# A change to a kernel

A Trainium2 kernel in raw Bass for eight cores. Each change is traced through the code before it is run; then its result is given, and at the end why.

## The inputs

From the reference program:

~~~python
kernel_name = 'mk_conv_attn_hybrid_d4_conv_nchw256_r4_e91ed0'
~~~

The reference program's inputs, by name, type and shape, before any split over the cores:

~~~text
x: float32 [4, 64, 32, 32]
L0_conv_ln1_w: float32 [2, 64]
L0_conv_ln1_b: float32 [2, 64]
L0_conv_in_proj_w: float32 [2, 256, 64]
L0_conv_conv_w: float32 [2, 128, 1, 3, 3]
L0_conv_conv_b: float32 [2, 128]
L0_conv_x_proj_w: float32 [2, 4, 36, 128]
L0_conv_dt_proj_w: float32 [2, 4, 128, 4]
L0_conv_dt_proj_b: float32 [2, 4, 128]
L0_conv_A_log: float32 [2, 512, 16]
L0_conv_Ds: float32 [2, 512]
L0_conv_out_norm_w: float32 [2, 128]
L0_conv_out_norm_b: float32 [2, 128]
L0_conv_out_proj_w: float32 [2, 64, 128]
L1_conv_w_reduce: float32 [16, 64]
L1_conv_b_reduce: float32 [16]
L1_conv_w_span: float32 [144, 16]
L1_conv_b_span: float32 [144]
L2_attn_Wh: float32 [64, 16]
L2_attn_bh: float32 [16]
L2_attn_Wl: float32 [64, 16]
L2_attn_bl: float32 [16]
L2_attn_Wg: float32 [64, 64]
L2_attn_bg: float32 [64]
L2_ffn_Wr: float32 [64, 8]
L2_ffn_br: float32 [8]
L2_ffn_ln_g: float32 [8, 64]
L2_ffn_ln_b: float32 [8, 64]
L2_ffn_W1: float32 [8, 64, 256]
L2_ffn_b1: float32 [8, 256]
L2_ffn_W2: float32 [8, 256, 64]
L2_ffn_b2: float32 [8, 64]
L3_attn_Wq: float32 [64, 32]
L3_attn_Wv: float32 [64, 32]
L3_attn_Vw: float32 [32]
L3_ffn_gate_w: float32 [16, 64]
L3_ffn_lattice_weights: float32 [16, 64, 64]
L3_ffn_out_w: float32 [64, 64]
L3_ffn_out_b: float32 [64]
L3_ffn_ln_g: float32 [64]
L3_ffn_ln_b: float32 [64]
~~~

## The kernel

This version passes the check below. Parts that the changes do not touch are left out, as marked.

~~~python
from contextlib import ExitStack
import concourse.bass as bass
from concourse import mybir
F32 = mybir.dt.float32
BF16 = mybir.dt.bfloat16
F32R = mybir.dt.float32r
ACT = mybir.ActivationFunctionType
ALU = mybir.AluOpType
AX = mybir.AxisListType
CORES, B, C, HW = 8, 4, 64, 32
SHARERS = CORES // B
L = HW * HW
HALF = L // 2
RUN = 4
MINE = HALF // SHARERS
PADW = HW + 2
LAYERS, DI, NS, KD, R = 2, 128, 16, 4, 4
DH = DI // 2
MS = NS // 2
PAIRS = KD * MS
UNITS = 2 * PAIRS
ORDER = (0, 2, 1, 3)
TAPS, PE_TAPS, ACT_TAPS = 9, 3, 3
# ... lines 24 to 27 left out
TB = L // 128
# ... lines 29 to 33 left out
SKIP_PAIRS = (8, 10)
BLOCKS = (1, 3, 2, 0)
LOADS = PAIRS
TURNED = tuple(range(0, PAIRS, 2))
def nth_unit(n):
    pair, dh = divmod(n, 2)
    t, j = divmod(pair, PAIRS)
    return t * PAIRS + j // 2 * 2 + dh + 1
# ... lines 42 to 47 stand in the diff
        out[name] = (at, rows, cols, row0)
        at += cols
    return out, at
ENTRY, ENTRY_COLS = columns([
    ("in_x", 128, DI, 0), ("in_z", 128, DI, 0), ("dt_down", R, KD * DI, 0), ("dt_up", R, KD * DI, 0),
# ... lines 53 to 75 left out
        self.sem, self.per = sem, per
    def at(self, turn=0, j=None):
        return turn * self.per + (self.per if j is None else j)
def program(nc, x, entry_w, layer_w, shared_w, pick_w, select_w, out):
    ctx = ExitStack()
    with ctx:
        def sb(name, shape, dt=F32):
            return ctx.enter_context(nc.sbuf_tensor(name, shape, dt))
        def pb(name):
            return ctx.enter_context(nc.psum_tensor(name, [128, L], F32))
        def flag(name, per=1):
            return Flag(ctx.enter_context(nc.semaphore(name)), per)
        EW = [sb(f"entry_weights_{i}", [128, ENTRY_COLS]) for i in range(LAYERS)]
        LW = [sb(f"layer_weights_{i}", [128, LAYER_COLS]) for i in range(LAYERS)]
# ... lines 90 to 96 stand in the diff
            at, rows, cols, row0 = (ENTRY if name in ENTRY else LAYER)[name]
            table = (EW if name in ENTRY else LW)[layer]
            return table[row0:row0 + rows, at + a:at + (cols if n is None else a + n)]
        def sw(name, a=0, n=None):
            at, rows, cols, row0 = SHARED[name]
            return SW[row0:row0 + rows, at + a:at + (cols if n is None else a + n)]
        xs = sb("xs", [C, L])
# ... lines 104 to 110 left out
        parts = sb("parts", [128, 2, L], F32R)
        W_dt = sb("W_dt", [DI, LAYERS, KD * DI])
        soft, delta = sb("soft", [DI, 4, L]), sb("delta", [DI, KD, L])
        lqhk = sb("lqhk", [128, 2, L])
        step_low, step_high = lqhk, delta
        du_high, du_low = soft[:, 0:2, :], soft[:, 2:4, :]
# ... lines 117 to 129 left out
        du_turned = padded[:, 1:1 + HW, 1:1 + HW]
# ... lines 131 to 141 left out
        own = slice(0, C), slice(C, 128)
# ... lines 143 to 170 left out
        P_y, P_b, P_c, P_m = pb("P_y"), pb("P_b"), pb("P_c"), pb("P_m")
# ... lines 172 to 182 left out
        def turned_part(b, q):
            at = b * 128 + q * DH
            return turned_drive[:, :, at:at + DH].rearrange("p h (r c) -> p h r c", c=HW)
        def du_block(b):
            rows = 128 // HW
            return du_turned[:, b * rows:(b + 1) * rows].rearrange("p (h r) c -> p h r c", h=2)
        def image(ap):
            return ap.rearrange("p (a b) -> p a b", b=HW)
# ... lines 191 to 219 left out
        act_tap, pool_tap = flag("act_tap", 2 * ACT_TAPS), flag("pool_tap", 2 * (ACT_TAPS - 1))
        conv_mm, u_ready, col_ready = flag("conv_mm", 2), flag("u_ready", 2), flag("col_ready")
        pick_out = flag("pick_out")
        proj_mm, part_row, part_col = flag("proj_mm", 2), flag("part_row"), flag("part_col")
# ... lines 224 to 231 stand in the diff
        du_mm, du_act, du_half = flag("du_mm", KD + 1), flag("du_act", KD), flag("du_half")
        scaled, scaled_half, drive_turned = flag("scaled", PAIRS // 2), flag("scaled_half"), flag("drive_turned", PAIRS)
        c_mm, slot_in = flag("c_mm", PAIRS // 2), [flag(f"slot_in_{i}") for i in range(3)]
# ... lines 235 to 240 stand in the diff
            t, i = divmod(load, LOADS)
            pair = t * PAIRS + (i - 1 if i % 2 else i + 1)
            return (pool_multiplied.sem, nth_pair(pair)) if i % 2 else (drive_out.sem, nth_unit(2 * pair + 1))
        y_out = flag("y_out", 3)
# ... lines 245 to 300 left out
        def _(sp):
            sp.dma_start(xs[:], x).then_inc(x_in.sem, 16)
            sp.dma_start(SW[:, 0:SCAN_COLS], shared_w[:, 0:SCAN_COLS]).then_inc(early_in.sem, 16)
            sp.dma_start(EW[0][:], entry_w[0]).then_inc(layer_in[0].sem, 16)
            sp.dma_start(LW[0][:], layer_w[0]).then_inc(layer_in[0].sem, 16)
            sp.dma_start(pick_in, pick_w).then_inc(pick_arrived.sem, 16)
            sp.dma_start(EW[1][:], entry_w[1]).then_inc(layer_in[1].sem, 16)
            sp.dma_start(LW[1][:], layer_w[1]).then_inc(layer_in[1].sem, 16)
            sp.dma_start(pick[:], select_w).then_inc(late_in.sem, 16)
            sp.dma_start(SW[:, SCAN_COLS:], shared_w[:, SCAN_COLS:]).then_inc(late_in.sem, 16)
            lower, upper = slice(0, DH), slice(DH, DI)
# ... lines 312 to 319 stand in the diff
                    if i % 16 == 0:
                        sp.wait_ge(bc_written.sem, bc_written.at(t, 16 * (i // 16 + 1)))
                    if load >= 3:
                        sp.wait_ge(*used(load - 3))
                    for q, rows in enumerate((lower, upper)):
                        row = bc_store[t, kk // 2, 2 * NS * (i % 2) + NS * (kk % 2) + q * MS + m, :]
                        sp.dma_start(slots[load % 3][rows], row.unsqueeze(0).broadcast_to([DH, L])).then_inc(
                            slot_in[load % 3].sem, 16)
                def spread_steps(kk):
                    g, i = t * KD + kk, kk % 2
                    sp.wait_ge(delta_out.sem, delta_out.at(t, kk + 2))
                    if g >= 2:
                        sp.wait_ge(exp_out.sem, (g - 1) * 2 * MS)
                    for rows in (lower, upper):
# ... lines 334 to 356 stand in the diff
                for i in range(4, LOADS):
                    load_rows(i)
                    kk = i // 8
                    if i % 8 == 7 and kk + 1 < KD:
                        spread_steps(kk + 1)
                    if i % 8 == 0:
                        spread_du(kk)
# ... lines 364 to 366 left out
            sp.wait_ge(y_ready.sem, y_ready.at())
            sp.dma_start(out, result[:]).then_inc(stored.sem, 16)
            sp.wait_ge(stored.sem, 16)
        @block.gpsimd
        def _(pool):
            nc.gpsimd.memset(zeros[:], 0.0).then_inc(cleared.sem, 1)
            nc.gpsimd.memset(padded[:], 0.0).then_inc(cleared.sem, 1)
            for t in range(LAYERS):
# ... lines 375 to 381 left out
                def delta_u(kk):
                    g = t * KD + kk
                    pool.wait_ge(delta_out.sem, delta_out.at(t, kk + 2))
                    if g >= 2:
                        pool.wait_ge(drive_out.sem, (g - 1) * MS)
                    nc.gpsimd.tensor_tensor(du_high[:, kk % 2, :], delta[:, kk, :], (u_row if kk < 2 else u_col)[:],
# ... lines 388 to 399 stand in the diff
                                                slots[load % 3], ALU.mult).then_inc(drive_out.sem, 1)
                def times_c(j):
                    pair, load = t * PAIRS + j, t * LOADS + j + 1
                    pool.wait_ge(*landed(load))
                    for dh in range(2):
# ... lines 405 to 411 stand in the diff
                        delta_u(kk + 1)
                    times_c(j)
                    if j + 3 < PAIRS:
                        drives(j + 3)
            pool.wait_ge(scaled.sem, scaled.at(LAYERS - 1))
# ... lines 417 to 441 left out
            nc.gpsimd.tensor_tensor(W1_parts[1], sw("W1"), W1_parts[0], ALU.subtract).then_inc(weights_ready.sem, 1)
            pool.wait_ge(tap_out.sem, tap_out.at())
            nc.gpsimd.memset(w_parts, 0.0).then_inc(cleared.sem, 1)
            for h, rows in enumerate(own):
                pool.wait_ge(*((x_two.sem, h) if h else (cleared.sem, WEIGHTS)))
                pool.wait_ge(x_one.sem, h + 1)
                nc.gpsimd.tensor_tensor(x_parts[own[1 - h], h, :], normed2[rows], x_parts[rows, h, :],
                                        ALU.subtract).then_inc(x_two.sem, 1)
        @block.scalar
        def _(act):
# ... lines 452 to 454 left out
            def square(cen, done, turn, P, sq, pieces, banks):
                for h, part in enumerate(pieces):
                    act.wait_ge(cen.sem, cen.at(turn, h + 1))
                    nc.scalar.activation(sq[:, part], P[:, banks[h]], ACT.Square).then_inc(done.sem, 1)
            def inverse_root(var, root, turn, eps, P, rs, pieces, banks):
                for h, part in enumerate(pieces):
                    act.wait_ge(var.sem, var.at(turn, h + 1))
                    nc.scalar.activation(rs[:, part], P[:, banks[h]], ACT.Ln, bias=sw(eps)).then_inc(root.sem, 1)
                    act.wait_ge(root.sem, root.at(turn, 2 * h + 1))
                    nc.scalar.activation(rs[:, part], rs[:, part], ACT.Exp, scale=-0.5).then_inc(root.sem, 1)
# ... lines 465 to 468 left out
            for t in range(LAYERS):
                square(ln_cen, ln_sq, t, P_b, next_sq, halves, halves)
                if t == 0:
                    act.wait_ge(pick_arrived.sem, 16)
                    nc.scalar.copy(pick_bc[:].rearrange("p a b -> p (a b)"), pick_in).then_inc(pick_out.sem, 1)
# ... lines 474 to 482 left out
                for h in range(2):
                    act.wait_ge(pad_full.sem, pad_full.at(t, h + 1))
                    for i in range(ACT_TAPS):
                        dy, dx = divmod(PE_TAPS + i, 3)
                        r0 = dy + h * HW // 2
                        nc.scalar.activation(image(scaled_taps[h * ACT_TAPS + i]),
                                             padded[:, r0:r0 + HW // 2, dx:dx + HW], ACT.Identity,
                                             scale=lw(t, "conv_w", PE_TAPS + i, 1)).then_inc(act_tap.sem, 1)
                act.wait_ge(z_mm.sem, z_mm.at(t))
                nc.scalar.activation(zgate[:], P_m[:], ACT.Silu, bias=in_bias[:, t, 1:2]).then_inc(z_gate.sem, 1)
                if t == 0:
                    act.wait_ge(layer_in[1].sem, layer_in[1].at())
                    for j, name in enumerate(("in_x", "in_z")):
                        last = nc.scalar.activation(in_w[:, 1, j * DI:(j + 1) * DI], lw(1, name), ACT.Identity,
                                                    scale=lw(1, "ln1_w"))
                    last.then_inc(in_folded[1].sem, 1)
                    act.wait_ge(prep_mm[1].sem, 1)
                    take_prepared(nc.scalar.copy, 1, P_y).then_inc(prep_out[1].sem, 1)
# ... lines 501 to 509 left out
                if t:
                    act.wait_ge(high_step.sem, high_step.at(t - 1))
                else:
                    act.wait_ge(pick_out.sem, 1)
                for h, part in enumerate(halves):
                    act.wait_ge(dt_mm.sem, dt_mm.at(t, h + 1))
                    nc.scalar.activation(delta[:, 0, part], P_m[:, part], ACT.Softplus,
                                         bias=lw(t, "dt_b", ORDER[0], 1)).then_inc(delta_out.sem, 1)
                nc.scalar.preload_act_table_set("natural_log_exp_and_others")
                def softplus_rest():
                    nc.scalar.preload_act_table_set("softplus")
                    act.wait_ge(soft_in.sem, soft_in.at(t))
                    act.wait_ge(soft_last.sem, soft_last.at(t))
                    for kk in range(1, KD):
                        nc.scalar.activation(delta[:, kk, :], delta[:, kk, :], ACT.Softplus).then_inc(delta_out.sem, 1)
                    nc.scalar.preload_act_table_set("natural_log_exp_and_others")
                act.wait_ge(proj_mm.sem, proj_mm.at(t, 1))
# ... lines 527 to 543 stand in the diff
                act.wait_ge(b_out.sem, b_out.at(t, 1))
# ... lines 545 to 557 stand in the diff
                        act.wait_ge(scanned.sem, n - 3)
                    at = (dh * KD + ORDER[kk]) * MS + m
                    kept = j % 2 == 0 or n % UNITS == UNITS - 1
                    nc.scalar.activation((kept_decays if kept else spread_decays)[dh],
                                         step_high[:, kk, :] if dh else step_low[:, kk % 2, :], ACT.Exp,
                                         scale=A_neg[:, t, at:at + 1]).then_inc(exp_out.sem, 1)
                first = t * PAIRS
                decay_of(0, 0)
# ... lines 566 to 600 stand in the diff
                        nc.scalar.activation(skips, sw("ident"), ACT.Identity,
                                             scale=D_sum[:, t:t + 1]).then_inc(skip_sum.sem, 1)
                    if j == 2 * MS:
                        act.wait_ge(summed.sem, 2 * (first + 2 * MS))
                        nc.scalar.copy(ysum[:], P_y[:]).then_inc(y_out.sem, 1)
                    if j == 2 * MS + 4 and t + 1 < LAYERS:
                        rates(t + 1)
                    if j == 3 * MS:
                        act.wait_ge(y_out.sem, y_out.at(t, 1))
                        nc.scalar.activation(bias_z[:], zgate[:], ACT.Identity, scale=lw(t, "on_b")).then_inc(bz_out.sem, 1)
# ... lines 611 to 616 left out
            def top_exp_act(f, n):
                act.wait_ge(f.diff.sem, f.diff.at(f.turn))
                nc.scalar.activation(weight[:, 0:f.blocks * n], weight[:, 0:f.blocks * n], ACT.Exp).then_inc(f.exp.sem, 1)
            def top_turn_act(f):
                for h in range(2):
                    act.wait_ge(f.tr.sem, f.tr.at(f.turn, h + 1))
                    nc.scalar.copy(wT_parts[:, f.pieces[h]], P_m[0:96, f.banks[h]]).then_inc(f.wT.sem, 1)
            def exp_act(b):
                N = pair_keys(BLOCKS[b], 0)
# ... lines 626 to 628 left out
            def turned_act(b):
                N = pair_keys(BLOCKS[b], 0)
# ... lines 631 to 633 left out
                nc.scalar.copy(probT[:, 0:N], P_c[:, 0:N]).then_inc(sc_T.sem, 1)
# ... lines 635 to 643 left out
            nc.scalar.activation(col[:, 3, 0:1], P_b[:, 0:1], ACT.Ln, bias=sw("eps5")).then_inc(group_act.sem, 1)
            act.wait_ge(group_act.sem, LOGGED)
            nc.scalar.activation(col[:, 4, 0:1], col[:, 3, 0:1], ACT.Exp, scale=-0.5).then_inc(group_act.sem, 1)
# ... lines 647 to 649 left out
            for j, (to, P, bias) in enumerate(((hk, P_b, "bh"), (lq, P_m, "bl"))):
                act.wait_ge(lh_mm.sem, j + 1)
                nc.scalar.activation(to, P[:], ACT.Identity, bias=sw(bias)).then_inc(lh_out.sem, 1)
            def exp_turned(n):
# ... lines 654 to 656 left out
                nc.scalar.copy(expd_T[:, n % 2, :], P_m[:]).then_inc(s_T.sem, 1)
            def denominators(h):
                act.wait_ge(av_mm.sem, av_mm.at(0, (h + 1) * TB // 2))
                nc.scalar.activation(rs[own[0], halves[h]], P_y[own[1], halves[h]], ACT.Ln).then_inc(den.sem, 1)
                act.wait_ge(den.sem, den.at(0, 2 * h + 1))
                nc.scalar.activation(rs[own[0], halves[h]], rs[own[0], halves[h]], ACT.Exp,
                                     scale=-1.0).then_inc(den.sem, 1)
# ... lines 664 to 677 left out
            for h, rows in enumerate(own):
                nc.scalar.copy(x_parts[rows, h, :], normed2[rows]).then_inc(x_one.sem, 1)
# ... lines 680 to 692 left out
            def value_act(i):
                act.wait_ge(pair_in.sem, V_TWO if i else V_ONE)
                nc.scalar.copy(value4[:, halves[i]], P_b[:, halves[i]]).then_inc(v4_out.sem, 1)
# ... lines 696 to 700 left out
            for b, k in enumerate(BLOCKS):
                for s in range(PAIR_STEPS):
# ... lines 703 to 717 left out
                    if g == 2:
                        act.wait_ge(pair_in.sem, V_TOKENS)
                        nc.scalar.copy(u_col[:, 0:HALF], P_c[:, 0:HALF]).then_inc(vt_out.sem, 1)
# ... lines 721 to 728 left out
            for i, rows in enumerate(own):
                for half_rows in own:
                    last = nc.scalar.copy(twice[half_rows, i * MINE:(i + 1) * MINE], normed_mine[rows])
            last.then_inc(dup_out.sem, 1)
            top_exp_act(top_lat, E3)
            top_turn_act(top_lat)
# ... lines 735 to 745 stand in the diff
                    for j, name in enumerate(("in_x", "in_z")):
                        last = nc.vector.tensor_scalar(in_w[:, t, j * DI:(j + 1) * DI], lw(t, name), lw(t, "ln1_w"),
                                                       None, ALU.mult)
                    last.then_inc(in_folded[t].sem, 1)
                for h, part in enumerate(halves):
                    dve.wait_ge(ln_rs.sem, ln_rs.at(t, 2 * h + 2))
                    nc.vector.tensor_tensor(next_nrm[:, part], P_b[:, part], next_rs[:, part], ALU.mult).then_inc(ln_out.sem, 1)
# ... lines 753 to 755 left out
                else:
                    nc.vector.tensor_copy(xs[:], P_b[0:C]).then_inc(x_out.sem, 1)
# ... lines 758 to 782 left out
                nc.vector.tensor_copy(image(u_col[:]), turned(u_row[:])).then_inc(col_ready.sem, 1)
                dve.wait_ge(rate_exp.sem, rate_exp.at(t))
                nc.vector.tensor_scalar(A_neg[:, t, :], A_exp[:, t, :], -1.0, None, ALU.mult).then_inc(rate_out.sem, 1)
                if t:
                    dve.wait_ge(drive_out.sem, drive_out.at(t - 1))
                for h, part in enumerate(halves):
                    dve.wait_ge(delta_out.sem, delta_out.at(t, h + 1))
                    nc.vector.tensor_tensor(du_high[:, 0, part], delta[:, 0, part], u_row[:, part],
                                            ALU.mult).then_inc(du_dve.sem, 1)
# ... lines 792 to 799 stand in the diff
                dve.wait_ge(du_half.sem, du_half.at(t))
                if t:
                    dve.wait_ge(drive_turned.sem, drive_turned.at(t - 1))
                for b in range(TB // 2, TB):
                    for q in range(2):
                        n = b * 2 * NS + q * MS
                        last = nc.vector.tensor_scalar(
                            turned_part(b, q), du_block(b),
                            b_turned[:, 0, n:n + 1], None, ALU.mult)
                last.then_inc(scaled_half.sem, 1)
                def scan(back, pair, dh):
                    n = 2 * pair + dh
                    dve.wait_ge(exp_out.sem, n + 1)
# ... lines 813 to 819 stand in the diff
                        decay = kept
                    nc.vector.tensor_tensor_scan(
                        place(pair, dh)[:, back], decay[:, back], drive[:, back], 0.0,
                        ALU.mult, ALU.add).then_inc(scanned.sem, 1)
                def times_c(pair, dh, part=slice(None)):
                    dve.wait_ge(scanned.sem, 2 * pair + dh + 1)
                    dve.wait_ge(c_mm.sem, nth_pair(pair))
                    to = place(pair, dh)[:, part]
                    return nc.vector.tensor_tensor(to, to, P_c[:, part], ALU.mult)
                first, end = t * PAIRS, (t + 1) * PAIRS
                for j in TURNED:
                    back = slice(None, None, -1) if ORDER[j // MS] >= 2 else slice(None)
                    for dh in range(2):
                        scan(back, first + j, dh)
                    if j == 0:
                        dve.wait_ge(dt_mm.sem, dt_mm.at(t))
                        nc.vector.tensor_scalar(delta[:, KD - 1, :], P_c[:], lw(t, "dt_b", ORDER[KD - 1], 1), None,
                                                ALU.add).then_inc(soft_last.sem, 1)
                    for dh in range(2):
                        scan(back, first + j + 1, dh)
# ... lines 840 to 847 stand in the diff
                dve.wait_ge(y_out.sem, y_out.at(t, 1))
                for h, part in enumerate(halves):
                    nc.vector.tensor_tensor(image(ysum[:, part]), image(ysum[:, part]),
                                            turned(P_y[:])[:, h * HW // 2:(h + 1) * HW // 2],
# ... lines 852 to 869 left out
            def top_choose(f, n, bias, take):
# ... lines 871 to 883 left out
                nc.vector.tensor_tensor(by_block(weight, f, n), lg, largest(0), ALU.subtract).then_inc(f.diff.sem, 1)
                chosen, equal, before = (by_block(ap, f, n) for ap in (above, equals, rank))
# ... lines 886 to 894 left out
            def top_weights(f, n):
# ... lines 896 to 911 left out
                nc.vector.tensor_tensor(w_out[2], w, bf, ALU.subtract).then_inc(f.dve.sem, 1)
            def max_dve(b):
                base, N, P = 5 * b, pair_keys(BLOCKS[b], 0), (P_y, P_b)[b % 2]
# ... lines 915 to 918 left out
                nc.vector.tensor_reduce(col[:, 0, b:b + 1], P[:, 0:N], AX.X, ALU.max).then_inc(sc_dve.sem, 1)
# ... lines 920 to 947 left out
            nc.vector.scalar_tensor_tensor(hid[own[1]], P_m[own[1], 0:HALF], 0.0, hid[own[1]], ALU.max,
                                           ALU.subtract).then_inc(group_dve.sem, 1)
# ... lines 950 to 956 left out
            for part in quarters:
                nc.vector.tensor_tensor(X[:, part], X[:, part], P_y[:, part], ALU.add).then_inc(inv_out.sem, 1)
# ... lines 959 to 961 left out
            nc.vector.scalar_tensor_tensor(hk[rows], P_b[rows], sw("bh")[rows], hk[rows], ALU.add,
                                           ALU.subtract).then_inc(lh_two.sem, 1)
            dve.wait_ge(lh_out.sem, 2)
            for i, part in enumerate(halves):
                if i:
                    nc.vector.memset(g_one[:, :, own[1]], 1.0).then_inc(g_out.sem, 1)
                    dve.wait_ge(g_mm.sem, g_mm.at())
                    nc.vector.tensor_tensor(g_one[:, :, own[0]], P_c[:, 0:TB * C].rearrange("p (t c) -> p t c", t=TB),
                                            sw("bg").unsqueeze(1).broadcast_to([128, TB, C]), ALU.add).then_inc(g_out.sem, 1)
                for rows in (slice(32, 64), slice(96, 128)):
                    nc.vector.scalar_tensor_tensor(lq[rows, part], P_m[rows, part], sw("bl")[rows], lq[rows, part],
                                                   ALU.add, ALU.subtract).then_inc(lh_two.sem, 1)
            for n in range(TB):
                dve.wait_ge(s_mm.sem, s_mm.at(0, n + 1))
                nc.vector.tensor_reduce(col[:, 0, n:n + 1], (P_b, P_c)[n % 2][:], AX.X, ALU.max).then_inc(s_max.sem, 1)
                dve.wait_ge(s_max.sem, s_max.at(0, n + 1))
                nc.vector.tensor_scalar(col[:, 1, n:n + 1], col[:, 0, n:n + 1], -1.0, None, ALU.mult).then_inc(s_neg.sem, 1)
                if n == 1:
                    dve.wait_ge(fold_mm.sem, 1)
                    nc.vector.tensor_tensor(b1g[:], P_y[:, HALF:HALF + 2 * E2], sw("b1"), ALU.add).then_inc(folded.sem, 1)
# ... lines 982 to 1025 left out
            for b, k in enumerate(BLOCKS):
                for s in range(PAIR_STEPS):
# ... lines 1028 to 1042 left out
                    if b == 1 and s == 5:
                        dve.wait_ge(lattice_mm.sem, 1)
                        nc.vector.tensor_copy(sw("lattice"), P_c[:, HALF:2 * HALF]).then_inc(lattice_out.sem, 1)
# ... lines 1046 to 1074 left out
        def _(pe):
# ... lines 1076 to 1093 left out
            for t in range(LAYERS):
                if t == 0:
# ... lines 1096 to 1098 left out
                    for part in halves:
                        half(P_b, sw("same_center"), xs, part).then_inc(ln_cen.sem, 1)
                for h, part in enumerate(halves):
                    pe.wait_ge(ln_sq.sem, ln_sq.at(t, h + 1))
                    half(P_c, sw("mean_upper"), next_sq, part).then_inc(ln_var.sem, 1)
# ... lines 1104 to 1107 left out
                for h, part in enumerate(halves):
                    pe.wait_ge(ln_out.sem, ln_out.at(t, h + 1))
                    half(P_c, in_w[:, t, 0:DI], next_nrm, part).then_inc(x_mm.sem, 1)
# ... lines 1111 to 1115 left out
                for h in range(2):
                    for tap in range(PE_TAPS):
                        dy, dx = divmod(tap, 3)
                        r0 = dy + h * HW // 2
                        last = nc.tensor.matmul(
                            P_b[:, halves[h]], lw(t, "conv", tap * DI, DI),
                            padded[:, r0:r0 + HW // 2, dx:dx + HW],
                            start=tap == 0, stop=tap == PE_TAPS - 1)
                    last.then_inc(conv_mm.sem, 1)
# ... lines 1125 to 1133 stand in the diff
                def turn_du(kk, P, blocks):
                    for b in blocks:
                        last = nc.tensor.transpose(P[:, b * 128:b * 128 + 128],
                                                   du_high[:, kk % 2, b * 128:b * 128 + 128], sw("ident"))
                    last.then_inc(du_mm.sem, 1)
                def turn_drive(pair, dh):
                    for b in range(TB):
                        last = nc.tensor.transpose((P_m, P_b)[dh][:, b * 128:b * 128 + 128],
                                                   turned_drive[:, dh, b * 128:b * 128 + 128], sw("ident"))
                    last.then_inc(drive_turned.sem, 1)
                if t == 0:
                    prepare(1, P_y)
                keep_warm(1, P_y if t else P_c)
                pe.wait_ge(z_gate.sem, z_gate.at(t))
                for h, part in enumerate(halves):
# ... lines 1149 to 1155 stand in the diff
                for h in range(2):
                    pe.wait_ge(du_dve.sem, du_dve.at(t, h + 1))
                    turn_du(0, P_y, range(h * TB // 2, (h + 1) * TB // 2))
                pe.wait_ge(b_out.sem, b_out.at(t, 1))
                time_steps(1)
                pe.wait_ge(pick_out.sem, 1)
                def spread_c(pair):
# ... lines 1163 to 1172 stand in the diff
                    nc.tensor.matmul(P_y[0:DH, halves[1]], zeros[:], SW[:, 0:HALF], start=False, stop=False)
                def add_skipped(h):
                    pe.wait_ge(skip_sum.sem, skip_sum.at(t))
# ... lines 1176 to 1192 stand in the diff
                pe.wait_ge(du_act.sem, du_act.at(t, 1))
                pe.wait_ge(du_half.sem, du_half.at(t))
                time_steps(2)
                pe.wait_ge(soft_in.sem, soft_in.at(t, 1))
                time_steps(3)
# ... lines 1198 to 1234 stand in the diff
                    pe.wait_ge(x_out.sem, t)
# ... lines 1236 to 1241 stand in the diff
                pe.wait_ge(multiplied.sem, nth_unit(2 * end - 1))
                add_up(end - 1, 1)
                for h, part in enumerate(halves):
                    pe.wait_ge(y_out.sem, y_out.at(t, h + 2))
                    half(P_m, sw("center128"), ysum[:], part).then_inc(on_cen.sem, 1)
                for h, part in enumerate(halves):
                    pe.wait_ge(on_sq.sem, on_sq.at(t, h + 1))
                    half(P_c, sw("mean128"), sq, part).then_inc(on_var.sem, 1)
# ... lines 1250 to 1252 left out
            def norm_pe(f, src, ready, first, step=1, turn=0, warm=0, bank=P_y):
                keep_warm(warm, bank)
                for h, part in enumerate(f.pieces):
                    pe.wait_ge(ready.sem, ready.at(turn, first + h * step))
# ... lines 1257 to 1284 left out
            nc.tensor.matmul(P_b[:, 0:1], sw("group"), col[:, 2, 0:1], start=True, stop=True).then_inc(group_mm.sem, 1)
# ... lines 1286 to 1326 left out
            def scores(n):
# ... lines 1328 to 1333 left out
                product((P_b, P_c)[n % 2], lq[:, n * 128:n * 128 + 128], hk).then_inc(s_mm.sem, 1)
# ... lines 1335 to 1406 left out
            def keys(i):
                nc.tensor.matmul(P_b[:, halves[i]], sw("Wv", i * 128, 128), normed, start=True, stop=True).then_inc(pair_in.sem, 1)
# ... lines 1409 to 1438 left out
            for b, k in enumerate(BLOCKS):
                P = (P_y, P_b)[b % 2]
# ... lines 1441 to 1495 left out
        at, rows, n, row0 = table[name]
# ... lines 1497 to 1524 left out
    rows = lambda a: np.broadcast_to(np.reshape(a, (1, -1)), (128, np.size(a)))
# ... lines 1526 to 1563 left out
def kernel(**inputs):
# ... lines 1565 to 1595 left out
    parts = np.stack([r.results[core]["out"] for core in range(CORES)])
    parts = parts.reshape(B, SHARERS, 2, C, MINE // RUN, RUN).transpose(0, 3, 2, 4, 1, 5)
    return np.ascontiguousarray(parts).reshape(B, C, HW, HW)
~~~

## The check

Each version is built for the chip and then run in the instruction-level simulator with its race detector on. The run must end, and the outputs must be finite and agree with the reference within bounds. A version can fail by a data race, a semaphore race, a deadlock, NaN or inf, wrong values, a read of memory that it has not written, or a refusal by the build. The simulator fills memory that was never written with NaN and refuses most reads of bytes that still belong to an earlier tile.

## Change 1, to the kernel above

~~~diff
--- before.py
+++ after.py
@@ -42,6 +42,9 @@
 def nth_pair(pair):
     t, j = divmod(pair, PAIRS)
     return t * (PAIRS // 2) + j // 2 + 1
+def sums_to(pair):
+    t, j = divmod(pair, PAIRS)
+    return t * UNITS + (2 * j if j % 2 and j + 1 < PAIRS else min(2 * j + 4, UNITS))
 def columns(spec):
     at, out = 0, {}
     for name, rows, cols, row0 in spec:
@@ -90,7 +93,7 @@
         SW = sb("shared_weights", [128, SHARED_COLS])
         pick = sb("pick", [3 * 32, E3, 128], BF16)
         pick_bc = sb("pick_bc", [128, 2 * MS, 128], F32R)
-        bc_rows = sb("bc_rows", [128, L])
+        bc_rows = sb("bc_rows", [C, L])
         bc_store = nc.dram_tensor("bc_store", (LAYERS, 2, 4 * NS, L), F32, kind="Internal").ap()
         b_turned = sb("b_turned", [128, 2, TB * 2 * NS])
         def lw(layer, name, a=0, n=None):
@@ -224,8 +227,10 @@
         dt_mm, soft_in, soft_last = flag("dt_mm", KD + 1), flag("soft_in", KD - 2), flag("soft_last")
         part_two = flag("part_two", 2)
         bc_copied, bc_written = flag("bc_copied", 2), flag("bc_written", 32)
-        low_step, low_du = flag("low_step", KD * 32), flag("low_du", KD * 32)
-        high_step, high_du = flag("high_step", KD * 16), flag("high_du", KD * 16)
+        low_step, low_du = flag("low_step", (KD - 1) * 32), flag("low_du", (KD - 1) * 32)
+        high_step, high_du = flag("high_step", (KD - 1) * 16), flag("high_du", (KD - 1) * 16)
+        first_spread = flag("first_spread", 4)
+        LOW_STEP, HIGH_STEP, LOW_DU, HIGH_DU = range(1, 5)
         delta_out = flag("delta_out", KD + 1)
         du_dve, du_pool = flag("du_dve", 2), flag("du_pool", KD - 1)
         b_mm, b_out = flag("b_mm", 2), flag("b_out", 2)
@@ -235,6 +240,12 @@
         pool_multiplied = flag("pool_multiplied", PAIRS // 2)
         exp_out, scanned, summed = (flag(n, UNITS) for n in ("exp_out", "scanned", "summed"))
         multiplied, drive_out = flag("multiplied", PAIRS), flag("drive_out", PAIRS)
+        def spread(t, kk, dh, of_du=False):
+            if kk == 0:
+                low, high = (LOW_DU, HIGH_DU) if of_du else (LOW_STEP, HIGH_STEP)
+                return first_spread.sem, first_spread.at(t, high if dh else low)
+            low, high = (low_du, high_du) if of_du else (low_step, high_step)
+            return (high.sem, high.at(t, kk * 16)) if dh else (low.sem, low.at(t, kk * 32))
         def landed(load):
             return slot_in[load % 3].sem, 32 * (load // 3 + 1)
         def used(load):
@@ -312,8 +323,7 @@
             for t in range(LAYERS):
                 def store_rows(c):
                     sp.wait_ge(bc_copied.sem, bc_copied.at(t, c + 1))
-                    rows = lower if c else upper
-                    sp.dma_start(bc_store[t, c], bc_rows[rows]).then_inc(bc_written.sem, 16)
+                    sp.dma_start(bc_store[t, c], bc_rows[:]).then_inc(bc_written.sem, 16)
                 def load_rows(i):
                     load, j = t * LOADS + i, i - 1 if i % 2 else i + 1
                     kk, m = divmod(j, MS)
@@ -334,23 +344,19 @@
                         sp.dma_start(step_low[rows, i, :], delta[lower, kk, :]).then_inc(low_step.sem, 16)
                 def spread_du(kk):
                     g, i = t * KD + kk, kk % 2
-                    sp.wait_ge(*((du_pool.sem, du_pool.at(t, kk)) if kk else (du_dve.sem, du_dve.at(t))))
+                    sp.wait_ge(du_pool.sem, du_pool.at(t, kk))
                     if g >= 2:
                         sp.wait_ge(drive_out.sem, (g - 1) * MS)
                     for rows in (lower, upper):
                         sp.dma_start(du_low[rows, i, :], du_high[lower, i, :]).then_inc(low_du.sem, 16)
                 def upper_steps(kk):
-                    sp.wait_ge(low_step.sem, low_step.at(t, (kk + 1) * 32))
+                    sp.wait_ge(*spread(t, kk, 0))
                     sp.dma_start(step_high[lower, kk, :], delta[upper, kk, :]).then_inc(high_step.sem, 16)
                 def upper_du(kk):
-                    sp.wait_ge(low_du.sem, low_du.at(t, (kk + 1) * 32))
+                    sp.wait_ge(*spread(t, kk, 0, of_du=True))
                     sp.wait_ge(du_mm.sem, du_mm.at(t, kk + 2))
                     sp.dma_start(du_high[lower, kk % 2, :], du_high[upper, kk % 2, :]).then_inc(high_du.sem, 16)
-                spread_steps(0)
-                spread_du(0)
                 store_rows(0)
-                upper_steps(0)
-                upper_du(0)
                 for i in range(4):
                     load_rows(i)
                 store_rows(1)
@@ -388,12 +394,12 @@
                                             ALU.mult).then_inc(du_pool.sem, 1)
                 def drives(j):
                     pair, kk = t * PAIRS + j, j // MS
-                    g, load = t * KD + kk, t * LOADS + j - 1
+                    load = t * LOADS + j - 1
                     pool.wait_ge(*landed(load))
                     for dh in range(2):
                         n = 2 * pair + dh
                         if j % MS == 1:
-                            pool.wait_ge(*((high_du.sem, (g + 1) * 16) if dh else (low_du.sem, (g + 1) * 32)))
+                            pool.wait_ge(*spread(t, kk, dh, of_du=True))
                         if pair >= 2:
                             pool.wait_ge(scanned.sem, n - 3)
                         nc.gpsimd.tensor_tensor(drives_of[dh], (du_high if dh else du_low)[:, kk % 2, :],
@@ -405,7 +411,29 @@
                         pool.wait_ge(scanned.sem, 2 * pair + dh + 1)
                         last = nc.gpsimd.tensor_tensor(place(pair, dh), place(pair, dh), slots[load % 3], ALU.mult)
                     last.then_inc(pool_multiplied.sem, 1)
+                def second_part(c):
+                    rows = slice(32, 64)
+                    pool.wait_ge((part_row, part_col)[c].sem, t + 1)
+                    pool.wait_ge(bc_copied.sem, bc_copied.at(t, c + 1))
+                    nc.gpsimd.tensor_tensor(parts[rows, c, :], bc_rows[rows], parts[rows, c, :],
+                                            ALU.subtract).then_inc(part_two.sem, 1)
+                lower, upper = own
+                pool.wait_ge(delta_out.sem, delta_out.at(t, 2))
+                if t:
+                    pool.wait_ge(exp_out.sem, exp_out.at(t - 1))
+                for rows in own:
+                    last = nc.gpsimd.tensor_copy(step_low[rows, 0, :], delta[lower, 0, :])
+                last.then_inc(first_spread.sem, 1)
+                pool.wait_ge(du_dve.sem, du_dve.at(t))
+                nc.gpsimd.tensor_copy(step_high[lower, 0, :], delta[upper, 0, :]).then_inc(first_spread.sem, 1)
+                for rows in own:
+                    last = nc.gpsimd.tensor_copy(du_low[rows, 0, :], du_high[lower, 0, :])
+                last.then_inc(first_spread.sem, 1)
+                pool.wait_ge(du_mm.sem, du_mm.at(t, 2))
+                nc.gpsimd.tensor_copy(du_high[lower, 0, :], du_high[upper, 0, :]).then_inc(first_spread.sem, 1)
+                second_part(0)
                 drives(1)
+                second_part(1)
                 for j in TURNED:
                     kk, m = divmod(j, MS)
                     if m == MS // 2 and kk + 1 < KD:
@@ -527,17 +555,15 @@
                 nc.scalar.copy(parts[0:64, 0, :], P_b[0:64]).then_inc(part_row.sem, 1)
                 def take_b(c):
                     act.wait_ge(b_mm.sem, b_mm.at(t, c + 1))
-                    nc.scalar.copy(b_turned[:, c, :], P_c[:, 0:TB * 2 * NS]).then_inc(b_out.sem, 1)
-                def scale_du(pair, blocks):
-                    j = pair - t * PAIRS
-                    kk, m = divmod(j, MS)
-                    for b in blocks:
-                        for q in range(2):
-                            n = b * 2 * NS + NS * (kk % 2) + q * MS + m
-                            last = nc.scalar.activation(
-                                turned_part(b, q), du_block(b),
-                                ACT.Identity, scale=b_turned[:, kk // 2, n:n + 1])
-                    last.then_inc(scaled.sem, 1)
+                    nc.scalar.copy(b_turned[:, c, :], (P_y if c else P_c)[:, 0:TB * 2 * NS]).then_inc(b_out.sem, 1)
+                def scale_du(pair, a, z):
+                    kk, m = divmod(pair - t * PAIRS, MS)
+                    for i in range(a, z):
+                        b, q = divmod(i, 2)
+                        n = b * 2 * NS + NS * (kk % 2) + q * MS + m
+                        last = nc.scalar.activation(turned_part(b, q), du_block(b), ACT.Identity,
+                                                    scale=b_turned[:, kk // 2, n:n + 1])
+                    return last
                 take_b(0)
                 act.wait_ge(du_mm.sem, du_mm.at(t, 1))
                 nc.scalar.copy(du_turned[:, 0:HW // 2], image(P_y[:, halves[0]])).then_inc(du_act.sem, 1)
@@ -545,13 +571,13 @@
                 act.wait_ge(du_act.sem, du_act.at(t, 1))
                 if t:
                     act.wait_ge(drive_turned.sem, drive_turned.at(t - 1))
-                scale_du(t * PAIRS, range(TB // 2))
+                scale_du(t * PAIRS, 0, TB).then_inc(scaled.sem, 1)
                 act.wait_ge(rate_out.sem, rate_out.at(t))
                 def decay_of(j, dh):
                     kk, m = divmod(j, MS)
-                    g, n = t * KD + kk, 2 * (t * PAIRS + j) + dh
+                    n = 2 * (t * PAIRS + j) + dh
                     if m == 0:
-                        act.wait_ge(*((high_step.sem, (g + 1) * 16) if dh else (low_step.sem, (g + 1) * 32)))
+                        act.wait_ge(*spread(t, kk, dh))
                     if j % 2:
                         act.wait_ge(scanned.sem, n - 1)
                     elif n >= 4:
@@ -566,35 +592,40 @@
                 decay_of(0, 1)
                 for j in TURNED:
                     kk, m = divmod(j, MS)
-                    def next_drive():
-                        if m == MS - 2:
-                            act.wait_ge(du_mm.sem, du_mm.at(t, kk + 3))
-                            nc.scalar.copy(du_turned, image(P_c[:])).then_inc(du_act.sem, 1)
-                            act.wait_ge(du_act.sem, du_act.at(t, kk + 2))
+                    more, turns = j + 2 < PAIRS, m == MS - 2
+                    ahead = more and not turns and j not in (0, 4)
+                    if ahead:
                         act.wait_ge(drive_turned.sem, nth_unit(2 * (first + j) + 1))
-                        scale_du(first + j + 2, range(TB))
-                    if j and j + 2 < PAIRS:
-                        next_drive()
+                        scale_du(first + j + 2, 0, 6)
                     if j == 0:
                         take_step(1)
                     decay_of(j + 1, 0)
                     if j == 0:
                         take_step(2)
+                    if ahead:
+                        scale_du(first + j + 2, 6, 10)
+                    if more and turns:
+                        act.wait_ge(du_mm.sem, du_mm.at(t, kk + 3))
+                        nc.scalar.copy(du_turned, image(P_c[:])).then_inc(du_act.sem, 1)
                     decay_of(j + 1, 1)
                     if j == 0:
-                        next_drive()
-                    if j + 2 < PAIRS:
+                        act.wait_ge(proj_mm.sem, proj_mm.at(t))
+                        nc.scalar.copy(parts[0:64, 1, :], P_y[0:64]).then_inc(part_col.sem, 1)
+                        act.wait_ge(bc_written.sem, bc_written.at(t, 16))
+                        act.wait_ge(part_two.sem, part_two.at(t, 1))
+                        nc.scalar.copy(bc_rows[:], P_y[64:128]).then_inc(bc_copied.sem, 1)
+                    if more:
+                        if turns:
+                            act.wait_ge(du_act.sem, du_act.at(t, kk + 2))
+                        if not ahead:
+                            act.wait_ge(drive_turned.sem, nth_unit(2 * (first + j) + 1))
+                        scale_du(first + j + 2, 10 if ahead else 0, 2 * TB).then_inc(scaled.sem, 1)
                         decay_of(j + 2, 0)
                         decay_of(j + 2, 1)
                     if j == 0:
-                        act.wait_ge(proj_mm.sem, proj_mm.at(t))
-                        nc.scalar.copy(parts[0:64, 1, :], P_y[0:64]).then_inc(part_col.sem, 1)
-                        if t:
-                            act.wait_ge(bc_written.sem, bc_written.at(t - 1))
-                        nc.scalar.copy(bc_rows[0:64], P_y[64:128]).then_inc(bc_copied.sem, 1)
+                        take_b(1)
                     if j == 2:
                         softplus_rest()
-                        take_b(1)
                     if j == 4:
                         act.wait_ge(late_in.sem, late_in.at())
                         act.wait_ge(skip_sum.sem, skip_sum.at(t, 1))
@@ -735,11 +766,6 @@
             norm_act(n_last, "eps5")
         @block.vector
         def _(dve):
-            def second_part(t, c):
-                rows = slice(32, 64)
-                dve.wait_ge((part_row, part_col)[c].sem, t + 1)
-                nc.vector.tensor_tensor(parts[rows, c, :], (P_b, P_y)[c][rows], parts[rows, c, :],
-                                        ALU.subtract).then_inc(part_two.sem, 1)
             for t in range(LAYERS):
                 if t == 0:
                     dve.wait_ge(layer_in[t].sem, layer_in[t].at())
@@ -792,8 +818,8 @@
                 dve.wait_ge(proj_mm.sem, proj_mm.at(t, 1))
                 if t:
                     dve.wait_ge(bc_written.sem, bc_written.at(t - 1))
-                nc.vector.tensor_copy(bc_rows[64:128], P_b[64:128]).then_inc(bc_copied.sem, 1)
-                second_part(t, 0)
+                    dve.wait_ge(part_two.sem, part_two.at(t - 1))
+                nc.vector.tensor_copy(bc_rows[:], P_b[64:128]).then_inc(bc_copied.sem, 1)
                 dve.wait_ge(du_mm.sem, du_mm.at(t, 2))
                 nc.vector.tensor_copy(du_turned[:, HW // 2:], image(P_y[:, halves[1]])).then_inc(du_half.sem, 1)
                 dve.wait_ge(b_out.sem, b_out.at(t, 1))
@@ -813,7 +839,7 @@
                     dve.wait_ge((drive_out if pair % 2 else drive_turned).sem, nth_unit(n))
                     before = pair - (2 if pair % 2 else 4)
                     if before >= 0:
-                        dve.wait_ge(summed.sem, 2 * before + 2)
+                        dve.wait_ge(summed.sem, sums_to(before))
                     kept, spread = kept_decays[dh], spread_decays[dh]
                     decay, drive = (kept, spread) if pair % 2 == 0 else (spread, drives_of[dh])
                     if n % UNITS == UNITS - 1:
@@ -840,8 +866,6 @@
                     times_c(first + j + 1, 0).then_inc(multiplied.sem, 1)
                     if j + 2 < PAIRS:
                         times_c(first + j + 1, 1).then_inc(multiplied.sem, 1)
-                    if j == 0:
-                        second_part(t, 1)
                 for part, done in zip(halves, (last_half, multiplied)):
                     times_c(end - 1, 1, part).then_inc(done.sem, 1)
                 dve.wait_ge(summed.sem, summed.at(t))
@@ -1125,9 +1149,9 @@
                 def time_steps(kk):
                     product((P_y, P_c)[kk % 2], W_dt[:, t, ORDER[kk] * DI:(ORDER[kk] + 1) * DI],
                             (u_row if kk < 2 else u_col)[:]).then_inc(dt_mm.sem, 1)
-                def project_turned(c):
+                def project_turned(c, P):
                     for b in range(TB):
-                        last = nc.tensor.matmul(P_c[:, b * 2 * NS:(b + 1) * 2 * NS],
+                        last = nc.tensor.matmul(P[:, b * 2 * NS:(b + 1) * 2 * NS],
                                                 (u_col if c else u_row)[:, b * 128:b * 128 + 128],
                                                 lw(t, "xproj", c * 128 + 64, 2 * NS), start=True, stop=True)
                     last.then_inc(b_mm.sem, 1)
@@ -1149,7 +1173,7 @@
                     pe.wait_ge(u_ready.sem, u_ready.at(t, h + 1))
                     half(P_m, W_dt[:, t, ORDER[0] * DI:(ORDER[0] + 1) * DI], u_row[:], part).then_inc(dt_mm.sem, 1)
                 product(P_b, lw(t, "xproj", 0, 128), u_row[:]).then_inc(proj_mm.sem, 1)
-                project_turned(0)
+                project_turned(0, P_c)
                 if t == 0:
                     pe.wait_ge(prep_out[1].sem, 1)
                     pe.wait_ge(late_in.sem, late_in.at())
@@ -1163,10 +1187,10 @@
                     kk, m = divmod(pair - t * PAIRS, MS)
                     product(P_c, pick_bc[0:64, MS * (kk % 2) + m, :], parts[0:64, kk // 2, :]).then_inc(c_mm.sem, 1)
                 def add_up(pair, h):
-                    kk, m = divmod(pair - t * PAIRS, MS)
+                    j = pair - t * PAIRS
                     for dh in range(2):
                         last = half(P_y[dh * DH:dh * DH + DH], sw("fold"), place(pair, dh), halves[h],
-                                    start=m == 0 and kk in (0, 2), stop=m == MS - 1 and kk in (1, 3))
+                                    start=j in (1, 2 * MS + 1), stop=j in (2 * MS - 2, PAIRS - 1))
                         if h:
                             last.then_inc(summed.sem, 1)
                 def hold_pace():
@@ -1176,17 +1200,12 @@
                     half(P_y, skips, u_row[:], halves[h], start=False, stop=False)
                 def join(weights, src, part, start=False, stop=False):
                     return half(P_b, weights, src, part, start, stop)
-                def keep_pace(j):
-                    if j in SKIP_PAIRS:
-                        add_skipped(SKIP_PAIRS.index(j))
-                    elif j + 1 != 2 * MS and j + 2 < PAIRS:
-                        hold_pace()
                 first, end = t * PAIRS, (t + 1) * PAIRS
                 pe.wait_ge(scaled.sem, nth_pair(first))
                 pe.wait_ge(scaled_half.sem, scaled_half.at(t))
                 pe.wait_ge(delta_out.sem, delta_out.at(t, 2))
                 turn_drive(first, 0)
-                pe.wait_ge(part_two.sem, part_two.at(t, 1))
+                pe.wait_ge(part_row.sem, part_row.at(t))
                 pe.wait_ge(bc_copied.sem, bc_copied.at(t, 1))
                 turn_drive(first, 1)
                 pe.wait_ge(col_ready.sem, col_ready.at(t))
@@ -1198,37 +1217,44 @@
                 pe.wait_ge(soft_in.sem, soft_in.at(t, 2))
                 product(P_y, lw(t, "xproj", 128, 128), u_col[:]).then_inc(proj_mm.sem, 1)
                 pe.wait_ge(soft_last.sem, soft_last.at(t))
+                pe.wait_ge(part_two.sem, part_two.at(t, 1))
                 spread_c(first + 1)
+                pe.wait_ge(part_col.sem, part_col.at(t))
+                pe.wait_ge(bc_copied.sem, bc_copied.at(t))
+                project_turned(1, P_y)
                 for j in TURNED:
                     pair, (kk, m) = first + j, divmod(j, MS)
-                    if j + 2 < PAIRS:
-                        pe.wait_ge(scaled.sem, nth_pair(pair + 2))
-                        for dh in range(2):
-                            pe.wait_ge(scanned.sem, 2 * pair + dh + 3)
-                            turn_drive(pair + 2, dh)
+                    if j + 2 == PAIRS:
+                        break
+                    pe.wait_ge(scaled.sem, nth_pair(pair + 2))
+                    for dh in range(2):
+                        pe.wait_ge(scanned.sem, 2 * pair + dh + 3)
+                        turn_drive(pair + 2, dh)
+                        if dh == 0 and j not in (0, 2 * MS):
+                            hold_pace()
                     if j == 0:
-                        pe.wait_ge(part_two.sem, part_two.at(t))
-                        pe.wait_ge(bc_copied.sem, bc_copied.at(t))
+                        pe.wait_ge(b_out.sem, b_out.at(t))
                     if j == 2 * MS:
                         pe.wait_ge(y_out.sem, y_out.at(t, 1))
-                    pe.wait_ge(pool_multiplied.sem, nth_pair(pair))
-                    add_up(pair, 0)
-                    add_up(pair, 1)
-                    keep_pace(j)
-                    if j + 2 == PAIRS:
-                        break
                     pe.wait_ge(multiplied.sem, nth_unit(2 * pair + 3))
-                    add_up(pair + 1, 0)
-                    add_up(pair + 1, 1)
-                    keep_pace(j + 1)
-                    if m == MS // 2 and kk + 1 < KD:
+                    turns = m == MS // 2 and kk + 1 < KD
+                    if turns:
                         pe.wait_ge(du_pool.sem, du_pool.at(t, kk + 1))
                         turn_du(kk + 1, P_c, range(TB))
+                    for h in range(2):
+                        add_up(pair + 1, h)
+                    pe.wait_ge(pool_multiplied.sem, nth_pair(pair))
+                    for h in range(2):
+                        add_up(pair, h)
+                    if turns:
                         pe.wait_ge(du_act.sem, du_act.at(t, kk + 2))
-                    if j == 2:
-                        project_turned(1)
-                        pe.wait_ge(b_out.sem, b_out.at(t))
+                    if j + 2 == 2 * MS:
+                        pe.wait_ge(part_two.sem, part_two.at(t))
                     spread_c(pair + 3)
+                    if j in SKIP_PAIRS:
+                        add_skipped(SKIP_PAIRS.index(j))
+                    elif j + 2 != 2 * MS:
+                        hold_pace()
                 pe.wait_ge(scanned.sem, 2 * end - 2)
                 pe.wait_ge(bz_out.sem, bz_out.at(t))
                 if t:
@@ -1236,6 +1262,9 @@
                 for part in halves:
                     join(sw("same_center"), xs, part, start=True)
                     join(join_w[:, t, :], bias_z, part)
+                pe.wait_ge(pool_multiplied.sem, nth_pair(end - 2))
+                for h in range(2):
+                    add_up(end - 2, h)
                 pe.wait_ge(last_half.sem, t + 1)
                 pe.wait_ge(multiplied.sem, nth_unit(2 * end - 2))
                 add_up(end - 1, 0)
~~~

### Trace

1. Hunks, in order.
- `sums_to` is added.
- `bc_rows` shrinks to [C, L].
- `low_step/high_step/low_du/high_du` count KD-1 spreads per layer; `first_spread` (4 per layer) and `spread()` are new.
- SP stores all of `bc_rows` and drops the kk=0 spread DMAs.
- Pool gains five partition-shifting copies plus one in `step_high`, and `second_part`.
- ACT splits `scale_du`, moves the column copy, and takes `take_b(1)` from P_y.
- DVE loses `second_part` and waits on `sums_to`.
- PE adds odd pairs before even ones, moves `project_turned(1)` to P_y, and adds the last pairs at the end.

2. Spread counts. For kk=1 to 3, two low DMAs give 32 each, so `kk * 32` is 32, 64, 96 = `per`; high gives 16, 32, 48 = `per`. For kk=0, Pool alone increments `first_spread` in the order LOW_STEP, HIGH_STEP, LOW_DU, HIGH_DU; layer 1 continues at 5. The loop calls `spread_du` at i=8, 16, 24, hence kk=1, 2, 3, so `du_pool.at(t, kk)` never has kk=0. The calls of `upper_steps` are left out; the new `per` assumes kk≥1.

3. Is `bc_rows` overwritten early? DVE fills it with P_b[64:128]; SP stores it and `second_part(0)` reads rows 32:64. ACT refills it after `bc_written.at(t, 16)` and `part_two.at(t, 1)`. The second store waits for `bc_copied` 2, so it cannot supply that 16. Layer 1 DVE waits for 32 and for `part_two` 2. Both readers are covered.

4. Does `second_part` subtract from the right numbers? It used P_b[32:64]; it now uses P_b[96:128]. Loads take B at offset 0 of the store and C at offset `2 * NS`=32, since odd i serves `times_c`. Store rows 32:64 are therefore C for both directions, which `pick_bc[0:64]` applies to `parts` as value plus remainder. P_b[32:64] must be the repeated C rows for that remainder to work. The weight packing is left out, but the use is consistent.

5. Pool's first copies, layer 0. `delta_out` 2 precedes the reads of `delta[lower, 0]`. `du_dve` 2 means DVE has read delta before `step_high[lower, 0]`, which is the same memory, is overwritten. `du_mm` 2 means PE has read `du_high` before its lower half is overwritten. Layer 1 adds `exp_out` 64 for `step_low`, and `du_dve` follows `drive_out.at(0)` on DVE for `du_low`. ACT and drives wait on the matching value, including Pool's own LOW_DU.

6. Does Pool overwrite its own source? The copy to `step_low[upper]` reads delta[0:64], and the later copy writes delta[0:64] with only `du_dve` between. `du_low[upper]` and `du_high[lower]` repeat this with `du_mm`. Neither semaphore follows the earlier Pool copy. The Trainium skill (GPSIMD Engine Reference) warns that a core starts its share of the next Pool instruction while others are unfinished, and describes the stale read of another core's write. Here a write follows a read, both in FIFO order per core, and a long wait usually separates them. `delta_u` does wait on Pool's own `drive_out`. This stays a possible race, not a certain one.

7. PE sum order. Loop j adds j+1, then j. Start at j=1 and 17 is the first addition of each group. Loop 14 adds 15 then 14, so stop at 14 is last; at the end 30 then 31. ACT's `summed` 32 needs 16 pairs, reached after loop 14. `hold_pace` is skipped at j=0, at 16 and after 14, so P_y is not written while ACT copies it.

8. `sums_to`. Before scan 16, before=12: 28 increments, which is loops 0 to 12, includes pair 12. Before scan 17, before=15: 30, reached after adding 15. Before=29 gives 58; before=30 or 31 gives 64; layer 1 pair 32 has before=28, giving 60. Every count covers the buffer's reader.

9. Does turning du deadlock? At j=4 PE turns du into P_c after `multiplied` of pair 5, adds both pairs and waits for `du_act` 2. ACT makes it at j=6 after `decay_of(7, 0)`, which needs scanned 13. Unit 12 needs `drive_turned` of pair 6, done in PE loop 4 before the wait, and `summed` 8 from loops 0 and 2. `times_c(5)` needs `spread_c(5)` from loop 2. It proceeds.

10. Startup cycle? SP loads 3 after `drive_out` 2, from `drives(1)`, which precedes `second_part(1)` on Pool. ACT's `proj_mm` 2 needs both `take_step` calls, which come earlier on ACT. Its `part_two` 1 precedes `drives(1)`. DVE `soft_last` needs scans 0 and `dt_mm` 5, all supplied. No cycle.

11. P_y and P_b. `project_turned(1, P_y)` follows `part_col` and both `bc_copied`; DVE no longer reads P_y or P_b for remainders. ACT's `take_b(1)` ends in `b_out`, awaited before the first add at j=0. `turn_drive(first, 1)` into P_b follows `part_row` and `bc_copied`. No two engines share a bank unordered.

12. ACT split. `scale_du(…, 0, 6)`, `6, 10` and `10, 16` cover all 16 pieces; the increment is on the last of a FIFO engine. At j=6, `du_act` is waited for before reading `du_turned`; the overwrite follows `du_mm`, behind PE's wait on `scaled`. At j=0 and 4 the whole range runs after `drive_turned`.

13. Weighing. Counts, banks and waits close. The riskiest new access is Pool's write of delta[0:64, 0] after its own cross-partition read; it is ordered by Pool's in-order queue, with an intervening wait on DVE. A data race there is the main alternative. The forecast is that the version passes.

Verdict before the run: it passes the check (chance of passing: 62 in 100).

### Result

The version failed with a data race.

~~~text
RaceCondition: Single-core race (core 0)
WRITE(delta) without proper synchronization with prior op READ(delta) which is Pool instruction #13, but this WRITE is only synchronized with Pool instructions through #11.
Prior Instruction I-357 :  PL TensorCopy out=[dt.float32@lqhk_set+131072:[[2048, 64], [1, 1024]]] in=[dt.float32@delta_set:[[4096, 64], [1, 1024]]]  update:S[first_spread]++1
Current Instruction I-359 :  PL TensorCopy wait:S[du_dve]>=2 out=[dt.float32@delta_set:[[4096, 64], [1, 1024]]] in=[dt.float32@delta_set+262144:[[4096, 64], [1, 1024]]]  update:S[first_spread]++1
~~~

## Trying a fix

Step 6 found this: I-357, Pool #13, is the second `step_low` copy, reading `delta[lower, 0]`; I-359 overwrites it behind only `du_dve>=2`, covering Pool through #11. Pool must wait for LOW_STEP there, and for LOW_DU before the identical `du_high` overwrite.

~~~diff
--- before.py
+++ after.py
@@ -426,4 +426,5 @@
                 last.then_inc(first_spread.sem, 1)
                 pool.wait_ge(du_dve.sem, du_dve.at(t))
+                pool.wait_ge(*spread(t, 0, 0))
                 nc.gpsimd.tensor_copy(step_high[lower, 0, :], delta[upper, 0, :]).then_inc(first_spread.sem, 1)
                 for rows in own:
@@ -431,4 +432,5 @@
                 last.then_inc(first_spread.sem, 1)
                 pool.wait_ge(du_mm.sem, du_mm.at(t, 2))
+                pool.wait_ge(*spread(t, 0, 0, of_du=True))
                 nc.gpsimd.tensor_copy(du_high[lower, 0, :], du_high[upper, 0, :]).then_inc(first_spread.sem, 1)
                 second_part(0)
~~~

The waits are for `first_spread` 1 and 3 in layer 0, and 5 and 7 in layer 1, each supplied by Pool's second copy just issued, so neither can deadlock and each covers both source reads. No count or space changes. The risk is a second fault that the first hid, in the reordered sums, the moved `second_part` or an access in left-out lines; the printed waits around those close. Chance of passing: 82 in 100.

The patched version failed with a data race.

~~~text
RaceCondition: Serialization hazard (Pool instruction with Q7 core 2 writing SBUF partitions 32-47 then Pool instruction with Q7 core 0 writing SBUF partitions 32-47): the earlier instruction is Pool instruction #17 and engine Pool is only synchronized with Pool instructions through #16 when the current instruction issues; two Q7 cores both reading, or both writing, the same 16 SBUF partitions at the same time can corrupt data and hang the Pool engine (seen on trn2 hardware). Make the Pool engine wait for the earlier instruction's completion before it issues the current one.
Earlier instruction:
I-365 :  PL TensorCopy wait:S[first_spread]>=3 out=[dt.float32@soft_set:[[4096, 64], [1, 1024]]] in=[dt.float32@soft_set+262144:[[4096, 64], [1, 1024]]]  update:S[first_spread]++1
Current instruction:
[cut]
~~~

### A second try, on top of the first

The first fault is gone; another, which it hid, shows. Pool #17 is I-365, the `du_high[lower, 0]` copy, started at partition 0, so core 2 writes 32-47. The cut current instruction is likely `second_part(0)`: it starts at partition 32, so core 0 writes 32-47, and only #16 is known complete through LOW_DU. The change moved these 32:64 subtractions from DVE to Pool without waits. The same slip stands at each boundary: `second_part(0)` into `drives(1)`, `drives(1)` into `second_part(1)`, and that into `times_c(0)`, since those products start at partition 0. The repair must let Pool complete its previous work before each `second_part` and complete `part_two` after it. Both waits fit inside that function; the half copies give any 16 partitions to one core.

~~~diff
--- before.py
+++ after.py
@@ -414,8 +414,11 @@
                 def second_part(c):
                     rows = slice(32, 64)
+                    pool.wait_ge(*((drive_out.sem, nth_unit(2 * t * PAIRS + 3)) if c else
+                                   (first_spread.sem, first_spread.at(t))))
                     pool.wait_ge((part_row, part_col)[c].sem, t + 1)
                     pool.wait_ge(bc_copied.sem, bc_copied.at(t, c + 1))
                     nc.gpsimd.tensor_tensor(parts[rows, c, :], bc_rows[rows], parts[rows, c, :],
                                             ALU.subtract).then_inc(part_two.sem, 1)
+                    pool.wait_ge(part_two.sem, part_two.at(t, c + 1))
                 lower, upper = own
                 pool.wait_ge(delta_out.sem, delta_out.at(t, 2))
~~~

Layer 0 waits for `first_spread` 4, `part_two` 1, `drive_out` 2, `part_two` 2; layer 1 for 8, 3, 34, 4. Pool has issued every counted increment by then, so no wait can deadlock, and all four core-mapping boundaries are closed. In layer 1 `delta_out` depends on layer 0's finished sums, ordering the half copies behind its products. What may remain is a fault in the reordered PE sums or in left-out lines. Chance of passing: 82 in 100.

The patched version passed the check.

The run confirms that both faults are gone and no further one shows; nothing was run on a chip. The patch cures them, giving up overlap between Pool's instructions. No run tested each wait alone. That the half copies are ordered behind Pool's earlier work on all partitions rests partly on left-out lines; for that, the runs are the only evidence here. "the printed waits around those close" was false of `second_part`: none covered the Pool instruction just before it. "Without waits" is false too: the move kept waits on `part_row`/`part_col` and added `bc_copied`; only waits for Pool's own work were missing.

## Why change 1 failed

The first rule comes from the message: when an earlier Pool instruction read the same bytes, a Pool write needs a wait that follows that reader's completion, or an explicit drain; queue order does not count. Before the change these spreads were DMAs, and `upper_steps` and `upper_du` waited for the `low_step` and `low_du` counts of the earlier reads.

The second message gives another rule: two Q7 cores must not both read, or both write, the same 16 partitions at once. Cores are counted from the operand's start, so two Pool instructions need a completion wait or an explicit drain between them where reads of theirs that start at different partitions overlap, or writes of theirs that start at different partitions overlap. The current instruction is cut from the message; that it is `second_part(0)` is inferred, since in the printed Pool code near I-365 only `second_part` has an operand that starts at partition 32. The subtraction on rows 32:64 had run on DVE, which has no such cores.

Harm on a chip is not shown for the first pair: the core that reads a partition of `delta` is also the one that writes it, and the same holds for `du_high`. The two waits of the first patch are therefore shown only to satisfy the check. The GPSIMD Engine Reference of the Trainium skill says that a core starts its next instruction while others are unfinished, and asks for a completion wait across cores. The second hazard is real on trn2: it can corrupt data and hang the Pool engine.

The trace in hindsight. Step 6 found the exact pair and then dismissed it: "Here a write follows a read, both in FIFO order per core, and a long wait usually separates them." Its order per core may hold here, but the detector gives no credit for it. Step 13 widened it to "ordered by Pool's in-order queue", which the skill page cited in step 6 denies between cores. Its "Counts, banks and waits close" is false too, since Pool's waits on its own work were missing. At turn 0 `du_dve` depends on no increment that follows the `step_low` copies, so it says nothing about them.

Step 6 also called it "a possible race, not a certain one". The detector judges ordering, not elapsed time, so the missing wait decides.

Step 5 is right that `du_mm` 2 covers PE's read of `du_high`. It does not cover Pool's own read in the `du_low` copies, which step 6 named and dismissed as well. The patched version closes it with the wait for LOW_DU.

No step found the second fault. Step 4 checked the values that `second_part` subtracts and step 10 its place in the startup order, but neither counted cores from partition 32 against the Pool work on either side. The patched version waits for Pool's own work before and after each call.

Step 1 miscounted: Pool gains six copies, `step_high` included, and four of them shift partitions. The copies to `step_low[lower]` and `du_low[lower]` do not.

To carry over. When work moves from DMA queues or DVE onto Pool, check each Pool write against every earlier Pool read not yet waited for, through aliases too, and require a wait that follows the reader's completion, by its own count or a later Pool copy's or product's, or an explicit drain; a wait on another engine serves only if its increment depends on that reader. Then compare the start partitions of each Pool instruction with those of the earlier Pool instructions not yet waited for: where two cores would both read, or both write, the same 16 partitions, Pool must wait for the earlier instruction.
